# A change to a kernel

A Trainium2 kernel in raw Bass. Each change is traced through the code before it is run; then its result is given, and at the end why.

## The inputs

From the reference program:

~~~python
kernel_name = 'mk_hybrid_d2_jaxref_r8_49b8dd'
~~~

The reference program's inputs, by name, type and shape:

~~~text
L0_attn_a_x: float32 [4, 256, 256]
L0_attn_a_Wq: float32 [256, 256]
L0_attn_a_Wk: float32 [256, 256]
L0_attn_a_Wv: float32 [256, 256]
L0_attn_a_Wg: float32 [256, 256]
L0_attn_a_Wp: float32 [256, 256]
L0_attn_b_norm_scale: float32 [256]
L0_attn_b_conv_w: float32 [256, 1, 4]
L0_attn_b_conv_b: float32 [256]
L0_attn_b_in_proj_w: float32 [768, 256]
L0_attn_b_dt_bias: float32 [256]
L0_attn_b_head_mix: float32 [16, 16]
L0_attn_b_out_proj_w: float32 [256, 256]
L0_ffn_w_gate: float32 [256, 8]
L0_ffn_w1: float32 [8, 256, 512]
L0_ffn_w3: float32 [8, 256, 512]
L0_ffn_w2: float32 [8, 512, 256]
L1_attn_a_W_qkv: float32 [768, 256]
L1_attn_a_b_qkv: float32 [768]
L1_attn_a_W_out: float32 [256, 256]
L1_attn_a_b_out: float32 [256]
L1_attn_b_Wq: float32 [256, 2048]
L1_attn_b_Wk: float32 [256, 2048]
L1_attn_b_Wv: float32 [256, 2048]
L1_attn_b_Wa: float32 [256, 2048]
L1_attn_b_ba: float32 [2048]
L1_attn_b_Wb: float32 [256, 16]
L1_attn_b_bb: float32 [16]
L1_attn_b_Wg: float32 [256, 2048]
L1_attn_b_Wo: float32 [2048, 256]
L1_attn_b_qconv_w: float32 [2048, 4]
L1_attn_b_qconv_b: float32 [2048]
L1_attn_b_kconv_w: float32 [2048, 4]
L1_attn_b_kconv_b: float32 [2048]
L1_attn_b_vconv_w: float32 [2048, 4]
L1_attn_b_vconv_b: float32 [2048]
L1_attn_b_ln_g: float32 [128]
L1_attn_b_ln_b: float32 [128]
L1_ffn_w_ln1: float32 [256]
L1_ffn_wq: float32 [256, 256]
L1_ffn_bq: float32 [256]
L1_ffn_wk: float32 [256, 256]
L1_ffn_bk: float32 [256]
L1_ffn_wv: float32 [256, 256]
L1_ffn_bv: float32 [256]
L1_ffn_wo: float32 [256, 256]
L1_ffn_w_ln2: float32 [256]
L1_ffn_w_router: float32 [256, 8]
L1_ffn_w_gate_e: float32 [8, 256, 176]
L1_ffn_w_up_e: float32 [8, 256, 176]
L1_ffn_w_down_e: float32 [8, 176, 256]
L1_ffn_w_sh_gate: float32 [256, 704]
L1_ffn_w_sh_up: float32 [256, 704]
L1_ffn_w_sh_down: float32 [704, 256]
L1_ffn_w_sh_eg: float32 [256, 1]
~~~

## The kernel

This version passes the check below. Parts that the changes do not touch are left out, as marked.

~~~python
import numpy as np
import concourse.bass as bass
from concourse import mybir
from contextlib import ExitStack
FP32 = mybir.dt.float32
PART = mybir.dt.float32r
BF16 = mybir.dt.bfloat16
ALU = mybir.AluOpType
ACT = mybir.ActivationFunctionType
AX = mybir.AxisListType
P = 128
B, T, D = 4, 256, 256
# ... lines 13 to 24 left out
        self.engine, self.sem, self.count, self.base = engine, sem, 0, 0
# ... lines 26 to 29 left out
class Core:
    def __init__(self, nc, ctx, args):
# ... lines 32 to 38 left out
        self.ident = sb("ident", [P, P])
        self.PS = ctx.enter_context(nc.psum_tensor("PS", [P, 8, NB], FP32))
# ... lines 41 to 63 left out
        I = EXPERT
# ... lines 65 to 74 left out
        self.core, self.nc, self.name = core, core.nc, name
# ... lines 76 to 89 left out
def setup(core):
    nc, s = core.nc, Stage(core, "setup")
    x_in, filled = s.sem("x_in"), s.sem("filled")
    with nc.Block() as block:
# ... lines 94 to 98 left out
        def _(pool):
# ... lines 100 to 104 left out
            nc.gpsimd.memset(core.ident[:], 0.0).then_inc(filled, 1)
            pool.wait_ge(filled, 4)
            nc.gpsimd.affine_select(out=core.ident[:], in_=core.ident[:], compare_op=ALU.not_equal,
# ... lines 108 to 120 left out
class Norm:
    def __init__(self, core, s, layer=True, rms_eps=None, weight=None, hidden=None, scratch=None):
        self.core, self.layer, self.rms_eps, self.weight = core, layer, rms_eps, weight
        self.src = core.X if layer else core.XN
        self.H = core.XN[:] if hidden is None else hidden
        self.use = 1 if layer and rms_eps is not None else 0
# ... lines 127 to 153 left out
        nc, mv, XT, PS = self.core.nc, self.mv, self.core.XT, self.core.PS
# ... lines 155 to 200 left out
        nc, mv, XT, PS = self.core.nc, self.mv, self.core.XT, self.core.PS
# ... lines 202 to 229 left out
    def tensor(self, pe):
        nc, PS = self.core.nc, self.core.PS
        for i in range(16):
            nc.tensor.transpose(PS[:, 4, 0:P], self.core.ident[:], self.core.ident[:])
        for q in range(2):
            h = self.half(q)
            for i in range(h.start, h.stop):
# ... lines 237 to 240 left out
                for k in range(KD):
                    last = nc.tensor.transpose(PS[:, 2 * k + q, (i - h.start) * P:(i - h.start + 1) * P],
                                               self.H[:, i, k * P:(k + 1) * P], self.core.ident[:])
# ... lines 244 to 251 left out
    nc, a, X, XT, PS = core.nc, core.a, core.X, core.XT, core.PS
# ... lines 253 to 383 left out
def moe(core, a="L0_ffn_"):
    nc, args, X, XN, XT, PS = core.nc, core.a, core.X, core.XN, core.XT, core.PS
    EW = core.EW
    I = EXPERT
# ... lines 388 to 401 left out
    before = s.sb("before", [P, P], BF16)
# ... lines 403 to 437 left out
    with nc.Block() as block:
# ... lines 439 to 483 left out
        def _(pe):
# ... lines 485 to 503 left out
            def turn(t):
# ... lines 505 to 508 left out
                for k in range(KD):
                    last = nc.tensor.transpose(PS[:, 0, k * P:(k + 1) * P], XS[:, t, k * P:(k + 1) * P], core.ident[:])
# ... lines 511 to 528 left out
            def turn_hidden(t):
# ... lines 530 to 532 left out
                for k in range(MI):
                    last = nc.tensor.transpose(PS[:, 1, k * P:(k + 1) * P], H[:, t % 2, k * P:(k + 1) * P], core.ident[:])
# ... lines 535 to 656 left out
def conv_scan(core):
    nc, a, X, XN, XT, PS = core.nc, core.a, core.X, core.XN, core.XT, core.PS
# ... lines 659 to 700 left out
    with nc.Block() as block:
# ... lines 702 to 735 left out
        def _(dve):
# ... lines 737 to 757 left out
            c.then(nc.vector.tensor_reduce(IM[:], core.ident[:].rearrange("p (h d) -> p d h", d=HD), AX.X, ALU.add))
# ... lines 759 to 886 left out
def softmax_attention(core, q, k, v, bq, bk, bv, wo, bo, rope, swapped, dst, **norm_args):
    nc, XT, PS = core.nc, core.XT, core.PS
# ... lines 889 to 939 left out
    with nc.Block() as block:
# ... lines 941 to 966 left out
        def _(pool):
# ... lines 968 to 971 left out
            nc.gpsimd.tensor_copy(IB[:], core.ident[:]).then_inc(consts, 1)
# ... lines 973 to 990 left out
        def _(pe):
# ... lines 992 to 1037 left out
            def turn(g, r):
# ... lines 1039 to 1046 left out
                for i in range(4):
                    last = nc.tensor.transpose(PS[:, 4 + r % 2, i * P:(i + 1) * P],
                                               PR[:, u % (2 * ROWS), i * P:(i + 1) * P], core.ident[:])
# ... lines 1050 to 1068 left out
            def back(i):
# ... lines 1070 to 1072 left out
                for j in range(4):
                    last = nc.tensor.transpose(PS[:, 7, j * P:(j + 1) * P], OC[:, j * P:(j + 1) * P], core.ident[:])
                last.then_inc(back_mm, 1)
            def columns(i):
                pe.wait_ge(on_d, i + 1)
                for kk in range(KD):
                    last = nc.tensor.transpose(PS[:, 7, kk * P:(kk + 1) * P],
                                               ON[:].rearrange("p h d -> p (h d)")[:, kk * P:(kk + 1) * P], core.ident[:])
# ... lines 1081 to 1117 left out
        def _(act):
# ... lines 1119 to 1121 left out
            nc.scalar.activation(warm[:], core.ident[:, 0:1], ACT.Exp)
# ... lines 1123 to 1164 left out
        def _(dve):
            norm.vector(dve)
            c = Chain(dve, chain_v)
            c.then(nc.vector.tensor_reduce(HALF[:], core.ident[:].rearrange("p (r e d) -> p e r d", e=2, d=HD), AX.XY,
# ... lines 1169 to 1244 left out
def routed_ffn(core):
    nc, a, X, XN, XT, PS = core.nc, core.a, core.X, core.XN, core.XT, core.PS
    I, SH = 176, 704
# ... lines 1248 to 1275 left out
    g_in, r_mm, log_d, sub_d, exp_d, chain_v, route_d, wt_mm, wt_d, wt_out, res_d = (s.sem(n) for n in (
        "g_in", "r_mm", "log_d", "sub_d", "exp_d", "chain_v", "route_d", "wt_mm", "wt_d", "wt_out", "res_d"))
# ... lines 1278 to 1311 left out
    with nc.Block() as block:
        @block.sync
        def _(sp):
# ... lines 1315 to 1325 left out
            sp.wait_ge(wt_d, 1)
# ... lines 1327 to 1360 left out
        def _(pe):
# ... lines 1362 to 1370 left out
            nc.tensor.transpose(PS[0:NT * R, 6, 0:P], weight[:].rearrange("p i r -> p (i r)"),
                                core.ident[:]).then_inc(wt_mm, 1)
            pe.wait_ge(wt_d, 1)
# ... lines 1374 to 1412 left out
            for i in range(NT):
                pe.wait_ge(yt_ev, KD * (i // 4 + 1))
                for k in range(KD):
                    last = nc.tensor.transpose(PS[:, 4 + i // 2, (i % 2) * D + k * P:(i % 2) * D + (k + 1) * P],
                                               YT[:, k, i * P:(i + 1) * P], core.ident[:])
# ... lines 1418 to 1420 left out
        def _(act):
# ... lines 1422 to 1431 left out
            nc.scalar.copy(WT[:], PS[0:NT * R, 6, 0:P]).then_inc(wt_d, 1)
# ... lines 1433 to 1506 left out
def delta_attention(core):
    nc, a, X, XN, XT, PS = core.nc, core.a, core.X, core.XN, core.XT, core.PS
# ... lines 1509 to 1517 left out
    NR = 4
# ... lines 1519 to 1532 left out
    S = sb("S", [P, BH, HD])
# ... lines 1534 to 1589 left out
    with nc.Block() as block:
# ... lines 1591 to 1651 left out
        def _(dve):
# ... lines 1653 to 1660 left out
            nc.vector.tensor_scalar(CEN[:], core.ident[:], -1.0 / HD, None, ALU.add)
# ... lines 1662 to 1666 left out
            nc.vector.tensor_reduce(SAME[:], core.ident[:].rearrange("p (k b s) -> p b k s", b=B, s=C), AX.XY, ALU.add)
            nc.vector.tensor_reduce(SAMEH[:], core.ident[:].rearrange("p (k b s) -> p b k s", b=2 * B, s=HC), AX.XY, ALU.add)
# ... lines 1669 to 1673 left out
    each = {"p_mm": 4 * H, "ev_d": 3 * H, "tap0": 2 * H, "tap_v": H, "tap_c": 6 * H, "conv_d": 3 * H, "act_d": 3 * H, "raw_d": H, "a_d": 1,
            "k_d": H, "gr_mm": 4, "gr_d": 4, "st_mm": NO * NS, "st_dv": NO * NS // 2, "st_da": NO * NS // 2, "f_mm": NO * NS,
            "f_d": NO * NS, "ds_d": NO, "dd_d": NC, "mk_d": NC, "mq_d": NC, "fp_d": NO * (NI - 1), "wdec_d": NO * (NI - 1), "kt_mm": NO * NR,
            "kr_d": NO * NR, "w_d": NC, "base_d": NC, "q_d": NC, "o_d": NC, "wt_mm": NR * NO, "wt_d": NR * NO,
            "kc_d": NO, "ch_mm": NO, "ch_d": NO, "cn_mm": 2 * NO, "cn_d": 2 * NO, "gh_d": NO, "gn_d": NO * NI, "wh_d": NC, "ht_mm": NC, "nh_d": NC,
            "res_mm": NC, "res_d": NC, "nw_mm": NO * HOPS, "nw_d": NO * HOPS, "nat_d": NO,
            "rest_mm": NO * (NI - 1), "up_mm": NO * NR, "sdec_d": NO, "sadd_d": NO * NR, "gate_mm": H, "gate_d": H, "cen_mm": NW,
# ... lines 1681 to 1684 left out
    (p_mm, ev_d, tap0, tap_v, tap_c, conv_d, act_d, raw_d, a_d, k_d, gr_mm, gr_d,
     st_mm, st_dv, st_da, f_mm, f_d, ds_d, dd_d, mk_d, mq_d, fp_d, wdec_d, kt_mm, kr_d,
     w_d, base_d, q_d, o_d, wt_mm, wt_d, kc_d, ch_mm, ch_d, cn_mm, cn_d, gh_d, gn_d, wh_d, ht_mm, nh_d,
# ... lines 1688 to 1697 left out
    beside = lambda o, jj: (range(NR) if jj == 1 else (), range(GATED[jj - 1] if jj else 0, GATED[jj]) if o else ())
# ... lines 1699 to 1704 left out
    with nc.Block() as block:
# ... lines 1706 to 1917 left out
        def _(pe):
# ... lines 1919 to 1943 left out
            def state_t(n, o, g):
# ... lines 1945 to 1947 left out
                for i in range(SB_):
                    last = nc.tensor.transpose(PS[:, 6 + g % 2, i * P:(i + 1) * P], S[:, SB_ * g + i, :], core.ident[:])
# ... lines 1950 to 1959 left out
            def key_rows(n, o, r):
                if r >= 2:
                    pe.wait_ge(kr_d, n * NO * NR + NR * o + r - 1)
                for i in range(4):
                    h = 4 * r + i
                    last = nc.tensor.transpose(PS[:, 6 + r % 2, i * P:(i + 1) * P],
                                               KQ[:, 0, o, B * h:B * (h + 1), :], core.ident[:])
                last.then_inc(kt_mm, 1)
            def turn(n, o, r):
                if r >= 2:
                    pe.wait_ge(wt_d, n * NR * NO + NR * o + r - 1)
                for i in range(4):
                    h = 4 * r + i
                    last = nc.tensor.transpose(PS[:, 6 + r % 2, i * P:(i + 1) * P], W[:, B * h:B * h + B, :], core.ident[:])
                last.then_inc(wt_mm, 1)
            def key_products(n, o):
                z = base_of(n)
                pe.wait_ge(gr_d, z["gr_d"] + 4)
                if o:
                    pe.wait_ge(sadd_d, z["sadd_d"] + NR * o)
# ... lines 1980 to 2005 left out
            def first_half(n, ci):
# ... lines 2007 to 2009 left out
                for g in range(2):
                    last = nc.tensor.transpose(PS[:, 7, g * P:(g + 1) * P], WH4[:, g * P:(g + 1) * P], core.ident[:])
# ... lines 2012 to 2023 left out
            def hop(n, o, jj, s):
# ... lines 2025 to 2028 left out
                for i in range(4):
                    last = nc.tensor.transpose(PS[:, 6, i * P:(i + 1) * P], WNS[:, s, i * P:(i + 1) * P], core.ident[:])
# ... lines 2031 to 2040 left out
            def update(n, o, r):
                z = base_of(n)
                pe.wait_ge(wt_d, z["wt_d"] + NR * o + r + 1)
                if r == 0:
                    pe.wait_ge(res_d, z["res_d"] + NI * (o + 1))
                else:
                    pe.wait_ge(sadd_d, z["sadd_d"] + NR * o + r)
# ... lines 2048 to 2064 left out
            def centre(n, g):
                z = base_of(n)
                if g == 0:
                    pe.wait_ge(o_d, z["o_d"] + NC)
                    pe.wait_ge(base_d, z["base_d"] + NC)
                    pe.wait_ge(wt_d, z["wt_d"] + NR * NO)
# ... lines 2071 to 2082 left out
            def spread(n, g):
                z = base_of(n)
                pe.wait_ge(root_d, z["root_d"] + g + 1)
                for i in range(NB // P):
                    at = g * NB // P + i
                    last = nc.tensor.matmul(PS[:, 5, i * P:(i + 1) * P], RT[:, at:at + 1].broadcast_to([P, P]),
                                            core.ident[:], start=True, stop=True)
# ... lines 2090 to 2092 left out
                pe.wait_ge(out_d, z["out_d"] + h // 2 + 1)
                if h == 0:
                    pe.wait_ge(wo_in, z["wo_in"] + 16)
                for i in range(2):
                    last = nc.tensor.matmul(PS[:, 7 * i, 0:D], VF[:, h * B * BT + i * P:h * B * BT + (i + 1) * P],
                                            WO[:, h, :], start=(h == 0), stop=(h == H - 1))
                last.then_inc(yo_mm, 1)
            def heads_and_norm(n):
                if n:
                    if n < NBLK:
                        update(n - 1, NO - 1, 0)
                    centre(n - 1, 0)
                    if n < NBLK:
                        update(n - 1, NO - 1, 1)
                    variance(n - 1, 0)
                    if n < NBLK:
                        update(n - 1, NO - 1, 2)
                        update(n - 1, NO - 1, 3)
                    spread(n - 1, 0)
                for k in range(1, H // 2 + 1):
                    if n and k < NW:
                        centre(n - 1, k)
                    if n < NBLK:
                        head(n, 2 * k - 2)
                    if n and k < NW:
                        variance(n - 1, k)
                    if n:
                        project(n - 1, 2 * k - 2)
                        project(n - 1, 2 * k - 1)
                    if n < NBLK:
                        head(n, 2 * k - 1)
                    if n and k < NW:
                        spread(n - 1, k)
            for n in range(NBLK):
                z = base_of(n)
                heads_and_norm(n)
                pe.wait_ge(ev_d, z["ev_d"] + 3 * H)
                pe.wait_ge(act_d, z["act_d"] + 3 * H)
                pe.wait_ge(raw_d, z["raw_d"] + H)
                pe.wait_ge(k_d, z["k_d"] + H)
                gram(0)
                if n:
                    pe.wait_ge(y_d, z["y_d"])
                for g in range(NS + 1):
                    if g < NS:
                        state_t(n, 0, g)
                    if g >= 1:
                        columns(n, 0, g - 1)
                gram(1)
                for o in range(NO):
                    key_products(n, o)
                    cross_products(n, o, range(1))
                    for jj in range(NI):
                        ci = o * NI + jj
                        rows, gates = beside(o, jj)
                        first_half(n, ci)
                        if jj == 0:
                            pe.wait_ge(res_d, z["res_d"] + ci + 1)
                            pe.wait_ge(cn_d, z["cn_d"] + 2 * o + 1)
                            cross_products(n, o, range(1, HOPS))
                            pe.wait_ge(cn_d, z["cn_d"] + 2 * o + 2)
                        elif jj < NI - 1:
                            pe.wait_ge(res_d, z["res_d"] + ci + 1)
                            for k in range(4):
                                nc.tensor.matmul(PS[:, 1 + k, 0:4 * QU], ZB[:, 0:P], ZB[:], start=True, stop=False)
                            for x in range(jj):
                                hop(n, o, jj, x)
                        else:
                            for h in gates[:2]:
                                gate(n, h)
                            gates = gates[2:]
                        pe.wait_ge(w_d, z["w_d"] + ci + 1)
                        if jj + 1 < NI:
                            hop(n, o, jj, jj)
                            pe.wait_ge(nw_d, z["nw_d"] + HOPS * o + hop_no(jj, jj) + 1)
                        for r in rows:
                            key_rows(n, o, r)
                        if rows:
                            pe.wait_ge(kr_d, z["kr_d"] + NR * (o + 1))
                        for h in gates:
# ... lines 2173 to 2178 stand in the diff
                    if o + 1 < NO:
# ... lines 2180 to 2185 stand in the diff
                                    pe.wait_ge(q_d, z["q_d"] + NI * (o + 1))
                                    pe.wait_ge(o_d, z["o_d"] + NI * (o + 1))
                                for g in range(4 * r - 4, 4 * r):
                                    state_t(n, o + 1, g)
                                    if g >= 1:
                                        columns(n, o + 1, g - 1)
                        columns(n, o + 1, NS - 1)
            heads_and_norm(NBLK)
        @block.scalar
        def _(act):
            def evacuate(n, h):
                r, z = h % 2, base_of(n)
                for i in range(3):
                    act.wait_ge(p_mm, z["p_mm"] + 4 * h + i + 1)
                    if h >= 2:
                        act.wait_ge(conv_d, z["conv_d"] + 3 * (h - 2) + i + 1)
                    if i < 2:
                        if h >= 2:
                            act.wait_ge(act_d, z["act_d"] + 3 * (h - 2) + i + 1)
                        nc.scalar.activation(TMP[:, r, i], PS[:, 1 + i, 0:B * WIN].rearrange("p (b t) -> p b t", b=B)[:, :, TAPS - 1:],
                                             ACT.Identity, bias=CB[:, i, h:h + 1], scale=CW[:, i, h, TAPS - 1:TAPS]).then_inc(tap0, 1)
                    nc.scalar.copy(RAW[:, r, i].rearrange("p b t -> p (b t)"), PS[:, 1 + i, 0:B * WIN]).then_inc(ev_d, 1)
                act.wait_ge(p_mm, z["p_mm"] + 4 * h + 4)
                if n:
                    act.wait_ge(var_mm, z["var_mm"] - NW + h // 2 + 1)
                nc.scalar.activation(A[:, B * h:B * h + B].rearrange("p b t -> p (b t)"), PS[:, 4, 0:B * BT],
                                     ACT.Identity, bias=CB[:, 3, h:h + 1]).then_inc(raw_d, 1)
            def silus(n, h):
                z = base_of(n)
                at = slice(B * h, B * h + B)
                if n and h == 0:
                    act.wait_ge(up_mm, z["up_mm"])
                if n:
                    act.wait_ge(out_d, z["out_d"] - NW + h // 2 + 1)
                for i, out in enumerate((KQ[:, 1, :, at, :], KQ[:, 0, :, at, :], V[:, at, :])):
                    act.wait_ge(conv_d, z["conv_d"] + 3 * h + i + 1)
                    x = TMP[:, h % 2, i]
                    if i < 2:
                        x = x.rearrange("p b (o t) -> p o b t", o=NO)
                    elif n:
                        act.wait_ge(yo_mm, z["yo_mm"] - H + h + 1)
                    nc.scalar.activation(out, x, ACT.Silu).then_inc(act_d, 1)
            def square(n, g):
                z = base_of(n)
                act.wait_ge(cen_mm, z["cen_mm"] + g + 1)
                if g == 0:
                    act.wait_ge(fp_d, z["fp_d"] + NO * (NI - 1))
                nc.scalar.activation(AF[:, g * NB:(g + 1) * NB], PS[:, 6, :], ACT.Square, scale=float(HD) ** -0.5).then_inc(sq_d, 1)
                nc.scalar.activation(VF[:, g * NB:(g + 1) * NB], PS[:, 6, :], ACT.Copy, scale=LN[:, 0:1]).then_inc(scaled_d, 1)
            def heads_and_norm(n):
                if n:
                    answer(n - 1, NC - 1)
                    square(n - 1, 0)
                for k in range(1, H // 2 + 1):
                    if n and k < NW:
                        square(n - 1, k)
                    if n < NBLK:
                        evacuate(n, 2 * k - 2)
                        if k > 1:
                            silus(n, 2 * k - 3)
                        evacuate(n, 2 * k - 1)
                        silus(n, 2 * k - 2)
                if n < NBLK:
                    silus(n, H - 1)
                if n:
                    act.wait_ge(yo_mm, H * n)
                    for i in range(2):
                        nc.scalar.copy(YB[:, i], PS[:, 7 * i, 0:D]).then_inc(y_d, 1)
            def state_copy(n, o, g):
                z = base_of(n)
                act.wait_ge(st_mm, z["st_mm"] + NS * o + g + 1)
                if g >= 3:
                    act.wait_ge(f_mm, z["f_mm"] + NS * o + g - 2)
                nc.scalar.copy(TR[:, g % 3, :], PS[:, 6 + g % 2, :]).then_inc(st_da, 1)
            def f_copy(n, o, g):
                act.wait_ge(f_mm, n * NO * NS + NS * o + g + 1)
                nc.scalar.copy(F[:, SB_ * g:SB_ * (g + 1)].rearrange("p n q t -> p (n q t)"),
                               PS[:, 5 * (g % 2), 0:SB_ * 2 * OC]).then_inc(f_d, 1)
            def keys_apart(n, o, x):
                if x == 0 and not o:
# ... lines 2266 to 2291 left out
            def key_rows(n, o, r):
                act.wait_ge(kt_mm, n * NO * NR + NR * o + r + 1)
# ... lines 2294 to 2298 left out
            def turn(n, o, r):
                act.wait_ge(wt_mm, n * NR * NO + NR * o + r + 1)
                nc.scalar.copy(WT(o)[:, 4 * r:4 * r + 4, :].rearrange("p h v -> p (h v)"),
                               PS[:, 6 + r % 2, :]).then_inc(wt_d, 1)
# ... lines 2303 to 2316 left out
            for n in range(NBLK):
# ... lines 2318 to 2322 left out
                for o in range(NO):
# ... lines 2324 to 2355 left out
                    for r in range(NR):
# ... lines 2357 to 2362 left out
        def _(dve):
# ... lines 2364 to 2487 left out
            def add_update(n, o, r):
                dve.wait_ge(up_mm, n * NO * NR + NR * o + r + 1)
# ... lines 2490 to 2526 left out
            for n in range(NBLK):
# ... lines 2528 to 2535 left out
                for o in range(NO):
# ... lines 2537 to 2540 left out
                    if o + 1 < NO:
                        dve.wait_ge(sdec_d, z["sdec_d"] + o + 1)
                        for r in range(NR + 1):
                            if r < NR:
# ... lines 2545 to 2572 left out
        core = Core(nc, ctx, args)
# ... lines 2574 to 2645 left out
~~~

## The check

Each version is built for the chip and then run in the instruction-level simulator with its race detector on. The run must end, and the outputs must be finite and agree with the reference within bounds. A version can fail by a data race, a semaphore race, a deadlock, NaN or inf, wrong values, a read of memory that it has not written, or a refusal by the build. The simulator fills memory that was never written with NaN and refuses most reads of bytes that still belong to an earlier tile.

## Change 1, to the kernel above

~~~diff
--- before.py
+++ after.py
@@ -2173,6 +2173,9 @@
                             gate(n, h)
                         if o:
                             pe.wait_ge(gate_d, z["gate_d"] + GATED[jj])
+                    if not o:
+                        for x in range(20):
+                            nc.tensor.transpose(PS[:, 6, 0:P], core.ident[:], core.ident[:])
                     pe.wait_ge(wdec_d, z["wdec_d"] + rests(o, NI - 1))
                     for r in range(NR):
                         turn(n, o, r)
@@ -2180,6 +2183,10 @@
                         for r in range(NR + 1):
                             if r < NR:
                                 update(n, o, r)
+                            if r == 0:
+                                pe.wait_ge(wt_d, z["wt_d"] + NR * (o + 1))
+                                for x in range(20):
+                                    nc.tensor.transpose(PS[:, 6, 0:P], core.ident[:], core.ident[:])
                             if r >= 1:
                                 pe.wait_ge(sadd_d, z["sadd_d"] + NR * o + r)
                                 if r == 1:
~~~

### Trace

1. The diff has two hunks, both in the PE stream of `delta_attention`.
 - Hunk 1: when `o == 0`, after the `jj` loop and before the `wdec_d` wait, 20 transposes of `core.ident` go into `PS[:, 6, 0:P]`. No semaphore is touched.
 - Hunk 2: at `r == 0` when `o + 1 < NO`, after `update(n, o, 0)`, there is a new wait `wt_d >= z["wt_d"] + NR*(o+1)`, then 20 more such transposes into bank 6.

2. Operands. `core.ident` is `[P, P]` in SBUF, written in `setup` by the memset and the `affine_select`. Earlier transposes in the program use it as the identity. Both inputs have 128 partitions, and the output is 128 fp32 columns, 512 bytes within one 2 KiB bank. The write goes from TensorE to PSUM. `Norm.tensor` contains the same form into bank 4, but legality rests on the shapes. No never-written data is read, and no added write touches SBUF.

3. Hunk 1: can bank 6 still have a reader? Its printed uses in this phase are `state_t`, `key_rows`, `hop` and `turn`. With `NR = 4`, `key_rows` at `jj == 1` fills banks 6, 7, 6, 7. The following line waits `kr_d >= z["kr_d"] + NR*(o+1)`, which is 4 for n=0, o=0, so all four copies are done. That closes `key_rows`.

4. `hop` transposes into bank 6. For jj=0 the call `hop(n, o, 0, 0)` is followed by a wait for `hop_no(0, 0) + 1` on `nw_d`. A middle `jj` issues the hops for x < jj, then `hop(n, o, jj, jj)`, and waits for its `nw_d` count too. The last hop before hunk 1 is at `jj = NI-2`, and its wait stands before the last trip. At `jj = NI-1` the branch issues no hop. Thus the hop readers are finished.

5. Does the last trip put anything else in bank 6? `first_half` prints transposes into bank 7 only; its remaining lines are left out. PE then waits `w_d >= z["w_d"] + ci + 1`. On trip jj=0 the same `first_half` and `w_d` wait precede a `hop` into bank 6, which fits with bank 6 holding nothing live there. `gate` is not called when `o` is 0, because `beside` gives an empty gate range. The remaining doubt is whether the consumer behind `wdec_d` reads bank 6, since hunk 1 sits before that wait. Its code is left out. No printed line places such a product in bank 6, so no fault is established.

6. After hunk 1, `turn(n, 0, 0)` transposes W into bank 6 on the same queue. The Trainium skill states that matmuls start and complete in program order, so the dummy data is overwritten before `wt_mm` rises. ACT reads only after `wt_mm`. A transpose needs no earlier accumulation in bank 6, and the dummy clears bits of bank 6 only. Banks 1 to 4 are untouched.

7. Hunk 2: who reads bank 6? Turns 0 and 2 fill it and ACT's `turn` copies it, incrementing `wt_d`. The new wait requires all four copies; for n=0, o=0 the value is 4. It therefore covers the bank-6 reads as well as bank 7. The increments come from the single ordered ACT queue, so the threshold is unambiguous.

8. Might `update(n, o, 0)` have its product in bank 6, still unread by `add_update`? Its output line is left out. Its printed wait for r=0 is `wt_d` at NR*o+1 plus `res_d`, so turn 2 in bank 6 need not be copied when update 0 runs. In `heads_and_norm`, `update(n-1, NO-1, 0)` is likewise followed by `centre(n-1, 0)`, whose result `square` reads from bank 6, with printed waits on `o_d`, `base_d` and `wt_d` but no `sadd_d`. Both orders point to an update bank other than 6. The printed evidence closes this as far as it can.

9. Can the new wait hang? All four PE turns are issued before it. PE turns 2 and 3 already need `wt_d` at 1 and 2. ACT's `turn` waits only on `wt_mm`, which reaches 4 without later PE work. Could ACT interleave something waiting on `state_t(n, o+1, ...)` between its turns? Part of that loop is left out, but those `state_t` writes reuse banks 6 and 7 and need turns 2 and 3 copied first, so such a dependency would already be circular. At o = NO-1 the hunk is absent.

10. The later `state_t(n, o+1, 0)` writes bank 6 after the dummies in PE order; ACT or DVE reads it only after `st_mm`. No count of any semaphore changes.

11. No fault follows from the printed lines. The riskiest new access is hunk 1's write ahead of `wdec_d`; the `nw_d` wait after the last hop and the `kr_d` wait close its printed readers. Hunk 2 is closed by its own `wt_d` wait. The forecast is a pass, with some risk of a bank-6 race through omitted code.

Verdict before the run: it passes the check (chance of passing: 88 in 100).

### Result

The version passed the check. It also gave the right result on a Trainium2 chip.

## Why change 1 passed

A near version failed with a data race:

~~~text
PsumBankConflict: PSUM bank conflict (core 0): PE WRITE(PS) and the earlier Activation READ(PS) both use PSUM bank 6, partitions 0-31, and nothing orders them: the earlier instruction is Activation instruction #963 and engine PE is only synchronized with Activation instructions through #962.
Prior Instruction I-20938 : ACT TensorCopy wait:S[stage_sem29]>=3 out=[dt.float32@KQ_delta9_set+1024:[[8192, 128], [1, 512]]] in=[dt.float32@PS_set+3072:[[4096, 128], [1, 512]]]  update:S[stage_sem30]++1
[cut]
~~~

From that version to this one:

~~~diff
--- before.py
+++ after.py
@@ -2185,4 +2185,5 @@
                                 update(n, o, r)
                             if r == 0:
+                                pe.wait_ge(wt_d, z["wt_d"] + NR * (o + 1))
                                 for x in range(20):
                                     nc.tensor.transpose(PS[:, 6, 0:P], core.ident[:], core.ident[:])
~~~

The easiest place to break is the second block of 20 transposes, which overwrites `PS[:, 6, 0:P]` right after `update(n, o, 0)`. `turn` fills bank `6 + r % 2`, so turns 0 and 2 use bank 6, and ACT's `turn` copies `PS[:, 6 + r % 2, :]` before it raises `wt_d`. Without the added wait, PE has only `wt_d` at 2, from turn 3 (`NR * o + r - 1`), and at 1, from update 0. That orders PE after the copies of turns 0 and 1, but not after that of turn 2.

The near version's message fits this. Its read at `PS_set+3072` is bank 6 (6 × 512), its wait `>=3` is that of turn 2 at n=0, o=0, and its output offset 1024 is 8 × 128. PE is synchronized only through #962, likely the copy of turn 1, and #963 is likely the copy of turn 2. The PE write is not identified by id; the lines that differ make a dummy transpose likely.

`pe.wait_ge(wt_d, z["wt_d"] + NR * (o + 1))` raises the threshold to 4, so all four copies are done. The rule that another engine's access to the same bank and quadrant must be ordered comes from the message and from the Trainium skill's page on PSUM.

In hunk 1 the `kr_d` wait covers the copies of `key_rows`, and the `nw_d` waits are those that follow the hops; the code that reads the hops' transposes is left out.

The trace in hindsight. The forecast was right. Step 7 decided it: the new wait needs four copies and so includes the copy of turn 2, the one the near version left unordered. Step 8 noted that update 0 does not need that copy. Steps 5, 8 and 9 rested in part on left-out lines: the consumer behind `wdec_d`, the output bank of `update`, and the rest of ACT's loop. The pass shows no conflict, wrong value or hang from these in the simulator, and the chip run gave the right result. It does not show which bank `update` uses.

To carry over. When filler PE transposes are placed in a PSUM bank that several rounds share, find the last round that filled that bank and check that PE has waited for that round's copy, not only for an earlier round's.
